# A change to a kernel

A Trainium2 kernel in raw Bass. Each change is traced through the code before it is run; then its result is given, and at the end why.

## The inputs

From the reference program:

~~~python
kernel_name = 'mk_gnn_ffn_d2_gnn_r8_1fa3ff'
~~~

The reference program's inputs, by name, type and shape:

~~~text
x: float32 [3750, 512]
src: int32 [60000]
dst: int32 [60000]
edge_type_8: int32 [60000]
edge_weight: float32 [60000]
L0_gnn_Wfc: float32 [8, 64, 512]
L0_gnn_Wa: float32 [8, 128]
L0_gnn_w1: float32 [256, 512]
L0_gnn_b1: float32 [256]
L0_gnn_w2: float32 [512, 256]
L0_gnn_b2: float32 [512]
L0_gnn_ln_g: float32 [512]
L0_gnn_ln_b: float32 [512]
L0_ffn_gate_weight: float32 [512, 16]
L0_ffn_w1: float32 [16, 512, 512]
L0_ffn_b1: float32 [16, 512]
L0_ffn_w2: float32 [16, 512, 512]
L0_ffn_b2: float32 [16, 512]
L1_gnn_W: float32 [512, 512]
L1_gnn_a_src: float32 [8, 64]
L1_gnn_a_dst: float32 [8, 64]
L1_gnn_et_emb: float32 [8, 8]
L1_gnn_ln_gamma: float32 [512]
L1_gnn_ln_beta: float32 [512]
L1_ffn_Wr: float32 [8, 512]
L1_ffn_br: float32 [8]
L1_ffn_W1: float32 [8, 512, 256]
L1_ffn_b1: float32 [8, 256]
L1_ffn_W2: float32 [8, 256, 512]
L1_ffn_b2: float32 [8, 512]
~~~

## The kernel

This version passes the check below. Parts that the changes do not touch are left out, as marked.

~~~python
from contextlib import ExitStack
import concourse.bass as bass
from concourse import mybir
F32 = mybir.dt.float32
BF16 = mybir.dt.bfloat16
I32 = mybir.dt.int32
ALU = mybir.AluOpType
ACT = mybir.ActivationFunctionType
AX = mybir.AxisListType.X
P = 128
N = 3750
D = 512
KC = D // P
NT = -(-N // P)
NPAD = NT * P
H, DH = 8, 64
E = 60000
CH = 16
GE = 256
J = GE // P
GC = 15
CL = GC * GE
EPAD = CH * CL
NG = EPAD // GE
NGR = -(-E // GE)
GS = 3
NB_PE = GC - GS
PHASES = 2
WIDE_PICK = 2 * GE
PB = NB_PE * GE // (PHASES * WIDE_PICK)
SR = PB * WIDE_PICK
PICKS = PHASES * CH * PB
SBT = 6
LEAD = 4
# ... lines 35 to 41 stand in the diff
STEPS_AT = (18, 20, 23, 26, 29)
BOUNDS_AT = (33, 36, 39, 42)
SPREADS_AT = tuple(range(2, 18, 2))
MODS_AT = tuple(m + 2 for m in SPREADS_AT)
Z_BEFORE = ((2, 5, 4, 5, 3), (2, 7, 3, 5, 3))
OH = 4
HT = NT // 2
STEPS = NGR + NT - 1
OPEN = 4
SCALE_BLOCK = 16
SCALE_RING = 64
SLOTS = 8
LOOK = NT - SLOTS
RING = LOOK + 5
WIDE = RING + 7
WIDE_FROM = 128
WIDE_GROUP = 104
HD = D // 2
GP = NG // 2
WORD = 256
PAD_DST = NPAD - 1
EPS = 1e-5
BIG = 1.0e30
TB = 3
NB = NT // TB
BT = TB * P
DFF0 = 256
E0 = 16
CAP = N // E0 * 2
Q0 = 4
PQ = CAP // Q0
E1, DFF1 = 8, 256
F1 = DFF1 // P
MT = (2 * N + E1 * (P - 1)) // P
NEVER = 9999.0
assert PB * PHASES * WIDE_PICK + GS * GE == CL and all(len(a) == GC + GS for a in TURNS_AT) and PB * PHASES <= 6 and HT * H <= P and HT * 2 == NT
assert NT % TB == 0 and MT % TB == 0 and NGR < WORD and GP <= P and J == 2 and PQ * Q0 == CAP and NG >= NGR and P * CH * GC * J == EPAD
class Chain:
    def __init__(self, eng, sem):
        self.eng, self.sem, self.base, self.k, self.i, self.per = eng, sem, 0, 0, None, 0
    def enter(self, i, per):
        self.base, self.k, self.i, self.per = self.base + self.k, 0, i, per
    def leave(self, rounds):
        assert self.k == self.per, (self.k, self.per)
        self.base, self.k, self.i = self.base + rounds * self.per, 0, None
    def __call__(self, ins):
        self.k += 1
        ins.then_inc(self.sem, 1)
        if self.i is None:
            self.eng.wait_ge(self.sem, self.base + self.k)
        else:
            self.eng.wait_ge(self.sem, self.i * self.per + (self.base + self.k))
def wait_here(eng, sem, value, passed):
    eng.wait_ge(sem, value)
    eng.sem_inc(passed, 1)
def bcast_last(ap, n):
    return ap.unsqueeze(len(ap.shape)).to_broadcast([*ap.shape, n])
class Core:
    pass
def setup(k):
    nc = k.nc
    with ExitStack() as ctx:
        sem = lambda n: nc.alloc_semaphore(name="setup_" + n)
        sb = lambda n, s, d: ctx.enter_context(nc.sbuf_tensor("setup_" + n, s, d))
        consts_ready, chain_sem, pool_chain = sem("consts_ready"), sem("chain"), sem("pool_chain")
        gate_i = sb("gate_i", [P, 1], I32)
        pmod_i = sb("pmod_i", [P, 2], I32)
        pmod = sb("pmod", [P, 2], F32)
        q7 = sb("q7", [P, P], F32)
        spread_at = sb("spread_at", [P, HT * H + P], F32)
        shifts = sb("shifts", [P, 30], I32)
        one_i = sb("one_i", [P, 30], I32)
        with nc.Block() as block:
            @block.gpsimd
            def _(pool):
                chain = Chain(pool, pool_chain)
                g = nc.gpsimd
                iota = lambda out, pattern, base=0, up=0: g.iota(out, pattern=pattern, base=base, channel_multiplier=up, allow_small_or_imprecise_dtypes=True)
                g.iota(gate_i[:, :], pattern=[[0, 1]], base=0, channel_multiplier=1)
                iota(k.steps[:, :], [[1, STEPS]])
# ... lines 122 to 160 left out
def front(k, name, layer, I, w_dram, a_src_dram, a_dst_dram):
    nc = k.nc
    slope = 0.01 if layer == 0 else 0.2
    with ExitStack() as ctx:
        sem = lambda n: nc.alloc_semaphore(name=name + n)
# ... lines 166 to 206 left out
        bn = sb("bn", [P, 2, SBT, 6], F32)
# ... lines 208 to 223 left out
        rows = sb("rows", [H, CH], F32)
# ... lines 225 to 227 left out
        x_padded, x_loaded = sem("x_padded"), [sem(f"x_loaded{b}") for b in range(NT // SBT)]
        lists_loaded, src_loaded, parts_ready, parts_stored = sem("lists_loaded"), sem("src_loaded"), sem("parts_ready"), sem("parts_stored")
        filled, table_filled, lasts_loaded, groups_ready, rows_gathered, inside_ready, next_ready, first_ready = (
            sem(n) for n in ("filled", "table_filled", "lasts_loaded", "groups_ready", "rows_gathered", "inside_ready", "next_ready", "first_ready"))
        ends_ready, ends_turned, compared, counted = sem("ends_ready"), sem("ends_turned"), sem("compared"), sem("counted")
        x_cleared, x_reloaded, sums_taken = sem("x_cleared"), sem("x_reloaded"), sem("sums_taken")
# ... lines 234 to 280 left out
        with nc.Block() as block:
            @block.sync
            def _(sp):
                def load_x(b):
                    rows = I["x"] if layer == 0 else k.x_rows
                    last = NT // SBT - 1
                    full = SBT - 1 if layer == 0 and b == last else SBT
                    sp.dma_start(k.x[:, b * SBT:b * SBT + full, :],
                                 rows[b * SBT * P:(b * SBT + full) * P, :].rearrange("(t p) d -> p t d", p=P)).then_inc(x_loaded[b], 16)
                    if layer == 0 and b == last:
                        sp.wait_ge(x_padded, 1)
                        sp.dma_start(k.x[0:N - (NT - 1) * P, NT - 1, :], rows[(NT - 1) * P:N, :]).then_inc(x_loaded[b], 16)
# ... lines 293 to 301 left out
                for b in range(2, NT // SBT):
                    load_x(b)
                if layer == 0:
# ... lines 305 to 309 left out
                    sp.dma_start(k.first_scores.rearrange("(p a r) h -> p a (r h)", p=P, a=5),
                                 fill.unsqueeze(1).to_broadcast([P, 5, (EPAD + NPAD) * H // P // 5])).then_inc(table_filled, 16)
                for c in range(CH):
                    rows = slice(c * H, (c + 1) * H)
                    if layer == 0:
                        sp.dma_start(wide[rows, :].bitcast(I32), I["dst_list"][c * CL:(c + 1) * CL + 2].partition_broadcast(H)).then_inc(wide_loaded, 16)
                    else:
                        sp.dma_start(wide[rows, 0:CL], I["weight_list"][c * CL:(c + 1) * CL].partition_broadcast(H)).then_inc(wide_loaded, 16)
                        sp.dma_start(e[rows, :].bitcast(I32), I["type_list"][c * CL:(c + 1) * CL].partition_broadcast(H)).then_inc(kinds_loaded, 16)
# ... lines 319 to 340 left out
                for n in range(Z0):
# ... lines 342 to 348 left out
            def _(pool):
# ... lines 350 to 370 left out
                if layer == 0:
                    pool.wait_ge(first_ready, 1)
                    pool.wait_ge(table_filled, 16)
# ... lines 374 to 381 left out
            def _(dve):
                v = nc.vector
                chain = Chain(dve, chain_sem)
                def stats(b):
                    dve.wait_ge(x_loaded[b], 32 if layer == 0 and b == NT // SBT - 1 else 16)
                    for j in range(SBT):
                        ins = v.bn_stats(bn[:, b % 2, j, :], k.x[:, b * SBT + j, :])
                    chain(ins)
                    for j in range(SBT):
                        ins = v.bn_aggr(k.mv[:, b * SBT + j, :], bn[:, b % 2, j, :])
                    ins.then_inc(var_ready, 1)
                def norm(b):
                    dve.wait_ge(std_ready, b + 1)
                    chain(v.reciprocal(k.rstd[:, b * SBT:(b + 1) * SBT], std[:, b * SBT:(b + 1) * SBT]))
                    for j in range(SBT):
                        n = b * SBT + j
# ... lines 398 to 429 left out
                for b in range(2, NT // SBT):
# ... lines 431 to 511 left out
                def between(m):
# ... lines 513 to 516 left out
                    if m == 0:
                        dve.wait_ge(table_filled, 16)
# ... lines 519 to 525 left out
                for u in range(2, min(Z0, ZS)):
                    dve.wait_ge(z_stored[u], 16 * len(range(u, Z0, ZS)))
# ... lines 528 to 549 left out
            def _(pe):
# ... lines 551 to 591 left out
                for n in range(Z0):
# ... lines 593 to 612 left out
                        nc.tensor.matmul(k.ps[4][:, 0:STEPS], k.ones[0:NT - 1, :], after_end[0:NT - 1, :], start=True, stop=True)
                        nc.tensor.matmul(k.ps[1][:, 0:NGR], k.ones[0:NT - 1, :], starts_by[0:NT - 1, 0:NGR], start=True, stop=True).then_inc(counted, 1)
                    if m == STEPS_AT[4] - 1:
                        pe.wait_ge(columns_ready, 1)
                        for j in range(J):
                            out = k.ps[(4, 1)[j]][:, 0:STEPS]
                            for a in range(2):
                                nc.tensor.matmul(out, dst_rows[:, a, j * P:(j + 1) * P], group_of[0:GP, a, :], start=(a == 0), stop=False)
                            mm = nc.tensor.matmul(out, k.ones[0:1, :], base_row[0:1, :], start=False, stop=True)
                        mm.then_inc(columns_made, 1)
                pe.wait_ge(table_ready, 1)
                parts = table[:, :, :, :].rearrange("p s (a t) h -> p s a (t h)", a=2)
                def turn_block(m):
                    kind, n = turn_order[m]
                    if kind == "g":
                        for j in range(J):
                            pe.wait_ge(gathered[n * J + j], 16 * CH)
                    else:
                        pe.wait_ge(d_loaded[n % DR], (n // DR + 1) * 32)
                    if m >= 1:
                        pe.wait_ge(turn_copied, m)
                    for j in range(J):
                        block_in = picked[:, picked_at(n, j)] if kind == "g" else g_d[:, n % DR, j, :]
                        mm = nc.tensor.transpose(k.ps[0][:, j * P:(j + 1) * P], block_in, k.ident[:, :])
                    mm.then_inc(turned, 1)
                for m in range(PICKS + 1):
                    if m < PICKS:
                        pe.wait_ge(onehot_ready, m + 1)
                        if m >= 2:
                            pe.wait_ge(mask_done, m - 1)
                        if m == (0 if Z0 > 2 else 1):
                            pe.wait_ge(z_copied, Z0)
                        for part in range(3):
                            for half in range(2):
                                mm = nc.tensor.matmul(k.ps[5 + m % 2][0:HT * H, :], parts[:, part, half, :], onehot[:, m % OH, half, :],
                                                      start=(part == 0 and half == 0), stop=(part == 2 and half == 1))
                        mm.then_inc(selected, 1)
                    side_work(m)
                    if m in turns_at:
                        turn_block(turn_order.index(turns_at[m]))
                    if m >= 1:
                        r, b = (m - 1) // PB, (m - 1) % PB
                        phase, c = r // CH, r % CH
                        pe.wait_ge(mask_done, m)
                        if phase == 1 and c == 0:
                            if b == 0:
                                if layer == 1:
                                    pe.wait_ge(mod_read, MP)
                                else:
                                    pe.wait_ge(columns_taken, J)
                            if b == PB - 1:
                                pe.wait_ge(sums_taken, 1)
                        at = HT * H - c * H
                        nc.tensor.matmul(sums[phase * PB + b], k.spread[0:HT * H, at:at + P], masked[0:HT * H, (m - 1) % 2, :],
                                         start=(c == 0), stop=(c == CH - 1)).then_inc(block_done, 1)
            @block.scalar
            def _(act):
                first = k.first_scores[0:EPAD].rearrange("(c g j p) h -> g j p c h", c=CH, g=GC, j=J)
                def root(b):
                    act.wait_ge(var_ready, b + 1)
                    nc.scalar.activation(std[:, b * SBT:(b + 1) * SBT], k.mv[:, b * SBT:(b + 1) * SBT, 1], ACT.Sqrt, bias=k.eps[:, 0:1]).then_inc(std_ready, 1)
                def load_dst(n):
                    for j in range(J):
                        act.dma_start(g_d[:, n % DR, j, :].rearrange("p (c h) -> p c h", c=CH), first[n, j]).then_inc(d_loaded[n % DR], 16)
                def take_scores(g):
                    w_ = len(group_tiles(g)) * P
                    act.wait_ge(scored, g + 1)
                    if g == 0:
                        act.wait_ge(wa_ready, 1)
                    if g >= 2:
                        act.wait_ge(s_turned, g - 1)
                    nc.scalar.copy(s_t[:, g % 2, 0:w_], k.ps[2 + g % 2][0:2 * H, 0:w_]).then_inc(s_taken, 1)
                root(0)
                for n in range(NT):
                    if n % SBT == 3 and n // SBT + 1 < NT // SBT:
                        root(n // SBT + 1)
                    act.wait_ge(hn_turned, n + 1)
                    nc.scalar.copy(k.x[:, n, :], k.ps[n % 2]).then_inc(hn_t_ready, 1)
                    if n >= LEAD and (n - LEAD) % SG == SG - 1:
                        take_scores((n - LEAD) // SG)
# ... lines 693 to 698 stand in the diff
                def take_sums(phase):
                    for b in range(PB):
                        act.wait_ge(block_done, ((phase + 1) * CH - 1) * PB + b + 1)
                        at = (phase * PB + b) * WIDE_PICK
                        nc.scalar.copy(e[:, at:at + WIDE_PICK], sums[phase * PB + b]).then_inc(sums_taken, 1)
                phase_end = CH * PB
                halfway = sum(m <= phase_end for m in turns_at)
                for m, (kind, n) in enumerate(turn_order):
                    if m == halfway:
                        take_sums(0)
                    if (kind, n) == ("d", 0):
                        act.wait_ge(scattered, 16 * NT)
                        for r in range(DR):
                            load_dst(r)
                    act.wait_ge(turned, m + 1)
                    out = d[:, block_cols(n)] if kind == "d" else e[:, block_cols(NB_PE + n)]
                    nc.scalar.copy(out, k.ps[0][:, 0:GE]).then_inc(turn_copied, 1)
                    if kind == "d" and n + DR < GC:
                        load_dst(n + DR)
                take_sums(1)
        PIECES = 5
        PW = CL // PIECES
        PT = PW // P
        av = k.alpha[:, :].rearrange("p (c g j h) -> p c g j h", c=CH, g=GC, j=J)
        TURNS = GC * J
        TG = 4
        TGS = -(-TURNS // TG)
        TR = 4
        turns_of = lambda u: range(u * TG, min(TURNS, (u + 1) * TG))
        backwards_of, values_of = (False, False, True, False, True), (0, 0, 1, 2, 1)
        ag = av.rearrange("p c g j h -> p (g j) c h")
        projected = lambda n: Z0 + sum(Z_BEFORE[layer][0:n + 1])
        def take_back(copy, u):
            own = turns_of(u)
            return copy(ag[:, own.start:own.stop, :, :], k.ps[2 + u % TR][:, 0:len(own) * P].rearrange("p (n c h) -> p n c h", c=CH, h=H))
        with nc.Block() as block:
# ... lines 735 to 747 stand in the diff
                    sp.wait_ge(bounds_stored, 16)
                sp.wait_ge(x_reloaded, 16 * (NT // SBT + (1 if layer == 0 else 0)))
                for u in range(ZS):
                    sp.wait_ge(z_stored[u], 16 * len(range(u, NT, ZS)))
            if layer == 0:
                @block.gpsimd
                def _(pool):
                    pool.wait_ge(z_ready, NT)
                    nc.gpsimd.memset(k.x[:, NT - 1, :], 0.0).then_inc(x_cleared, 1)
            @block.vector
            def _(dve):
                v = nc.vector
                chain = Chain(dve, scan_chain)
                turns = [0]
                def scan(out, vals, backwards):
                    step = -1 if backwards else 1
                    near, far = (NEXT, TO_LAST) if backwards else (PREV, TO_FIRST)
                    chain(v.tensor_tensor_scan(out[:, ::step], bounds[:, near, ::step], vals[:, ::step], -BIG, ALU.add, ALU.max))
                    end = out[:, 0:1] if backwards else out[:, CL - 1:CL]
                    v.tensor_scalar(cc[:, int(backwards), 0, :], k.chunk_sel[:, 1:CH + 1], end, None, ALU.mult).then_inc(to_pe, 1)
                    turns[0] += 1
                    dve.wait_ge(from_pe, turns[0])
                    cv = carry[:, 1:CH + 1]
                    chain(v.tensor_copy(rows[:, :], k.ps[0][0:H, CH:2 * CH]))
                    v.tensor_tensor_scan(cv[:, ::step], rows[:, ::step], k.ps[0][0:H, 0:CH][:, ::step], -BIG, ALU.add, ALU.max).then_inc(to_pe, 1)
                    turns[0] += 1
                    dve.wait_ge(from_pe, turns[0])
                    chain(v.tensor_tensor(back[:, :], k.ps[1][:, 0:CH], k.chunk_sel[:, 1:CH + 1], ALU.mult))
                    chain(v.tensor_reduce(init[:, :], back[:, :], AX, ALU.add))
                    return bounds[:, far, :]
                def scan_sum(out, vals):
                    chain(v.tensor_tensor_scan(out[:, :], flags[:, 0, :], vals[:, :], 0.0, ALU.mult, ALU.add))
                    v.tensor_scalar(cc[:, 2, 0, :], k.chunk_sel[:, 1:CH + 1], out[:, CL - 1:CL], None, ALU.mult).then_inc(to_pe, 1)
                    turns[0] += 1
                    dve.wait_ge(from_pe, turns[0])
                    chain(v.tensor_copy(rows[:, :], k.ps[0][0:H, CH:2 * CH]))
                    v.tensor_tensor_scan(carry_sum[:, 1:CH + 1], rows[:, :], k.ps[0][0:H, 0:CH], 0.0, ALU.mult, ALU.add).then_inc(to_pe, 1)
                    turns[0] += 1
                    dve.wait_ge(from_pe, turns[0])
                    chain(v.tensor_tensor(back[:, :], k.ps[1][:, 0:CH], k.chunk_sel[:, 1:CH + 1], ALU.mult))
                    chain(v.tensor_reduce(init[:, :], back[:, :], AX, ALU.add))
                    chain(v.scalar_tensor_tensor(out[:, :], flags[:, 1, :], init[:, 0:1], out[:, :], ALU.mult, ALU.add))
                if layer == 0:
                    dve.wait_ge(bounds_ready, 4)
                else:
                    dve.wait_ge(bounds_loaded, 16)
                v.tensor_copy(pen[:, 0:1], bounds[:, TO_FIRST, CL - 1:CL])
                v.memset(carry[:, :], -BIG)
                v.memset(carry_sum[:, :], 0.0)
                chain(v.tensor_copy(pen[:, 1:2], bounds[:, TO_LAST, 0:1]))
                for n in range(2):
                    v.tensor_scalar(cc[:, n, 1, :], k.chunk_sel[:, 1:CH + 1], pen[:, n:n + 1], None, ALU.mult)
                s_dst = spread_out
                far = scan(s_dst, d, False)
                chain(v.scalar_tensor_tensor(s_dst[:, :], far, init[:, 0:1], s_dst[:, :], ALU.add, ALU.max))
                chain(v.tensor_tensor(e[:, :], e[:, :], s_dst[:, :], ALU.add))
                chain(v.scalar_tensor_tensor(e[:, :], e[:, :], slope, e[:, :], ALU.mult, ALU.max))
                if layer == 1:
                    chain(v.tensor_tensor(e[:, :], e[:, :], wide[:, 0:CL], ALU.mult))
                    dve.sem_inc(wide_read, 1)
                upto = spread_out
                far = scan(upto, e, False)
                chain(v.scalar_tensor_tensor(upto[:, :], far, init[:, 0:1], upto[:, :], ALU.add, ALU.max))
                far = scan(d, upto, True)
                chain(v.scalar_tensor_tensor(d[:, :], far, init[:, 0:1], d[:, :], ALU.add, ALU.max))
                if layer == 1:
                    chain(v.tensor_scalar(d[:, :], d[:, :], 0.0, None, ALU.max))
                for n in range(PIECES):
                    at = slice(n * PW, (n + 1) * PW)
                    v.tensor_tensor(e[:, at], e[:, at], d[:, at], ALU.subtract).then_inc(to_act, 1)
                dve.wait_ge(flags_ready, 1)
                chain(v.tensor_copy(pen[:, 2:3], flags[:, 1, CL - 1:CL]))
                v.tensor_scalar(cc[:, 2, 1, :], k.chunk_sel[:, 1:CH + 1], pen[:, 2:3], None, ALU.mult)
                dve.wait_ge(from_act, PIECES)
                scan_sum(d, spread_out)
                total = spread_out
                far = scan(total, d, True)
                for n in range(PIECES):
                    at = slice(n * PW, (n + 1) * PW)
                    v.scalar_tensor_tensor(total[:, at], far[:, at], init[:, 0:1], total[:, at], ALU.add, ALU.max).then_inc(logs_in, 1)
# ... lines 828 to 836 left out
            def _(act):
# ... lines 838 to 841 left out
                done = [Z0]
# ... lines 843 to 871 left out
            def _(pe):
                for n in range(5):
                    for t in range(projected(n - 1) if n else Z0, projected(n)):
# ... lines 875 to 891 left out
def aggregate(k, name, layer):
    nc = k.nc
    with ExitStack() as ctx:
        sem = lambda n: nc.alloc_semaphore(name=name + n)
# ... lines 896 to 1072 left out
def finish_layer0(k, I):
    nc = k.nc
    name = "fin0_"
    with ExitStack() as ctx:
        sem = lambda n: nc.alloc_semaphore(name=name + n)
# ... lines 1078 to 1103 left out
        with nc.Block() as block:
            @block.sync
            def _(sp):
# ... lines 1107 to 1112 left out
                tiles = lambda rows, n: rows.rearrange("(i j p) d -> i p j d", j=TB, p=P)[n]
# ... lines 1114 to 1272 left out
def finish_layer1(k, I):
    nc = k.nc
    name = "fin1_"
    with ExitStack() as ctx:
        sem = lambda n: nc.alloc_semaphore(name=name + n)
# ... lines 1278 to 1291 left out
        with nc.Block() as block:
            @block.sync
            def _(sp):
# ... lines 1295 to 1297 left out
                blocks = lambda rows: rows.rearrange("(i j p) d -> i p j d", j=TB, p=P)
# ... lines 1299 to 1368 left out
def choose_tokens(k, I):
    nc = k.nc
    name = "choose_"
    with ExitStack() as ctx:
        sem = lambda n: nc.alloc_semaphore(name=name + n)
# ... lines 1374 to 1533 left out
def experts0(k, I):
# ... lines 1535 to 1538 left out
    with ExitStack() as ctx:
        sem = lambda n: nc.alloc_semaphore(name=name + n)
# ... lines 1541 to 1733 left out
def route1(k, I):
    nc = k.nc
    name = "route1_"
    with ExitStack() as ctx:
        sem = lambda n: nc.alloc_semaphore(name=name + n)
# ... lines 1739 to 1904 left out
def experts1(k, I):
    nc = k.nc
    name = "exp1_"
    with ExitStack() as ctx:
        sem = lambda n: nc.alloc_semaphore(name=name + n)
# ... lines 1910 to 2068 left out
        k.before = sb("before", [P, P], F32)
# ... lines 2070 to 2106 left out
        for layer in range(2):
# ... lines 2108 to 2121 left out
def kernel(**inputs):
# ... lines 2123 to 2127 left out
    pad = lambda v, fill: np.concatenate([v, np.full(EPAD - E, fill, v.dtype)])
# ... lines 2129 to 2131 left out
    arrays = {
        "x": a["x"],
        "src_groups": by_group(src), "src_chunks": by_chunk(src), "dst_rows": dst.reshape(NG, GE), "dst_lasts": dst.reshape(NG, GE)[:, -1],
        "dst_list": np.concatenate([np.full(1, -1, dst.dtype), dst, np.full(1, -1, dst.dtype)]),
# ... lines 2136 to 2152 left out
    I = {n: nc.dram_tensor("in_" + n, v.shape, mb.dt.from_np(v.dtype), kind="ExternalInput").ap() for n, v in arrays.items()}
# ... lines 2154 to 2157 left out
~~~

## The check

Each version is built for the chip and then run in the instruction-level simulator with its race detector on. The run must end, and the outputs must be finite and agree with the reference within bounds. A version can fail by a data race, a semaphore race, a deadlock, NaN or inf, wrong values, a read of memory that it has not written, or a refusal by the build. The simulator fills memory that was never written with NaN and refuses most reads of bytes that still belong to an earlier tile. The race detector takes semaphore waits and drains, with what follows from them, as order. Queue order serves between TensorE's matmuls and transposes, except in the row-tile case below; on another engine it does not order a compute instruction's write after an earlier compute instruction's read, whatever the distance. It also counts as data races, when nothing orders them, two engines on one PSUM bank and 32-partition quadrant, reads included; two matmuls from different row tiles of one tiling mode into one bank and quadrant; and two Pool instructions in which different Q7 cores both read or both write the same 16 partitions, the cores being counted from each operand's start partition. A wait on an engine's compute instruction covers its earlier compute instructions. Most reads of SBUF or PSUM bytes last written under another tensor's name are refused, padding included.

## Change 1, to the kernel above

~~~diff
--- before.py
+++ after.py
@@ -35,7 +35,7 @@
 HNS = 4
 DR = 5
 ZS = 4
-Z0 = 2
+Z0 = 8
 TURNS_AT = ({**{50 + 3 * n: ("d", n) for n in range(GC - 3)}, 86: ("d", 12), 92: ("d", 13), 94: ("d", 14), 30: ("g", 0), 70: ("g", 1), 89: ("g", 2)},
             {**{30 + 3 * n: ("d", n) for n in range(GC - 3)}, 70: ("d", 12), 73: ("d", 13), 91: ("d", 14), 47: ("g", 0), 67: ("g", 1), 88: ("g", 2)})
 PICKS_BEFORE = (1, 0)
@@ -693,6 +693,8 @@
                 for g in range((NT - LEAD) // SG, NSG):
                     take_scores(g)
                 for n in range(Z0):
+                    if layer == 0 and n == 2:
+                        act.wait_ge(table_filled, 16)
                     take_z(act, n)
                 if layer == 1:
                     act.wait_ge(mod_read, MP)
@@ -735,13 +737,16 @@
             @block.sync
             def _(sp):
                 rows = I["x"] if layer == 0 else k.x_rows
+                def reload(b):
+                    full = SBT - 1 if layer == 0 and b == NT // SBT - 1 else SBT
+                    sp.dma_start(k.x[:, b * SBT:b * SBT + full, :],
+                                 rows[b * SBT * P:(b * SBT + full) * P, :].rearrange("(t p) d -> p t d", p=P)).then_inc(x_reloaded, 16)
+                for b in range(Z0 // SBT):
+                    reload(b)
                 for n in range(Z0, NT):
                     store_z(sp, n)
                     if n % SBT == SBT - 1:
-                        b = n // SBT
-                        full = SBT - 1 if layer == 0 and n == NT - 1 else SBT
-                        sp.dma_start(k.x[:, b * SBT:b * SBT + full, :],
-                                     rows[b * SBT * P:(b * SBT + full) * P, :].rearrange("(t p) d -> p t d", p=P)).then_inc(x_reloaded, 16)
+                        reload(n // SBT)
                 if layer == 0:
                     sp.wait_ge(x_cleared, 1)
                     sp.dma_start(k.x[0:N - (NT - 1) * P, NT - 1, :], rows[(NT - 1) * P:N, :]).then_inc(x_reloaded, 16)
~~~

### Trace

1. The hunks in order.
   - Constant `Z0` goes from 2 to 8. It sets the trip counts of SP's, PE's and Act's `for n in range(Z0)` in `front`'s first block, DVE's waits on `z_stored[2]` and `z_stored[3]`, PE's `z_copied` wait, and `projected`, `done` and the second block's store loop.
   - Act gains `act.wait_ge(table_filled, 16)` before `take_z(act, 2)` in layer 0.
   - SP's second block gets `reload(b)`, called for `range(Z0 // SBT)` at the start and then at each `n % SBT == SBT - 1`. It touches `k.x`, `rows` and `x_reloaded`.

2. Constants: N = 3750 gives NT = 30, with SBT = 6 and ZS = 4. Z0 // SBT = 1. Tiles 0 to 7 are projected in the first block, tiles 8 to 29 in the second.

3. Is the number of reloads still right? Before, n ran from 2 to 29 and reloaded at n = 5, 11, 17, 23, 29, which is five DMAs. Now `reload(0)` comes first, and n from 8 to 29 reloads at 11, 17, 23, 29, which is four more. The layer 0 remainder DMA makes six. The wait is `16 * (NT // SBT + 1)` = 96 in layer 0 and 80 in layer 1. Both totals match. Without the new call block 0 would be missed and the wait would never be met; the call closes that.

4. Are the reload slices unchanged? Inside `reload`, b = 4 in layer 0 gives `full` = 5, so tiles 24 to 28 are loaded and tile 29 is left for the memset and the partial DMA. In the old code the same choice used `n == NT - 1`, and n = 29 gives b = 4, so the two tests agree. `reload(0)` writes tiles 0 to 5.

5. Does `reload(0)` overwrite tiles that a projection still reads? Tiles 0 to 5 hold the transposed `hn` written by Act's `nc.scalar.copy(k.x[:, n, :], ...)`. Their projections are in PE's first-block loop over range(8). PE then executes `pe.wait_ge(z_copied, Z0)`, which with Z0 = 8 comes at m = 0, so all eight products were finished and copied before any pick. The second block starts after the first has ended on all engines. Score matmuls of these tiles precede in PE order, and Act's `take_scores` waits on `scored`. DVE's norm writes precede the transposes that `hn_turned` counts. All accesses to those bytes lie behind the first block.

6. Does `reload(1)` harm tiles 6 and 7, projected early? It runs at n = 11 after `store_z(sp, 11)`, which follows tile 11's projection. PE projects in order, so tiles 8 to 11 have been read by then. Tiles 6 and 7 were read in block one. No reader is left.

7. Does the second block's schedule run past 30? Layer 0: `projected` gives 8 + 2 = 10, then 15, 19, 24, 27. Layer 1 gives 10, 17, 20, 25, 28. Both stay at or below NT = 30, with three or two tiles left over. Act starts from `done = [Z0]` = 8 and PE from `Z0`, and the store loop starts at 8, so the starting points agree. Pool's `z_ready` wait of NT counts all 30 and is independent of the split.

8. The z ring. Slots follow n modulo 4, as `len(range(u, NT, ZS))` shows. With Z0 = 8 each slot is used twice in block one: 0 and 4, 1 and 5, 2 and 6, 3 and 7. Reuse at n = 4 needs the store of n = 0. `take_z` is defined among lines left out. It already serves reuse up to n = 29 in the second block, and `z_stored` is one semaphore per slot, so the per-slot count 16, 32 applies equally here. The final waits for u = 0 and 1 are 16 * 8 = 128 and for u = 2 and 3 are 16 * 7 = 112, unaffected.

9. Slots 2 and 3 are new in block one. Who else uses those bytes? DVE has `for u in range(2, min(Z0, ZS))`, formerly empty, now u = 2, 3 with values 16 * len(range(2, 8, 4)) = 32 and 16 * len(range(3, 8, 4)) = 32. This fits slots that share bytes with a later DVE buffer, both stores having landed before the reuse. The layer 0 table fill reads `fill`, and the new Act wait precedes n = 2, the first write to slot 2. If `fill` lies in those slots, the write after read is ordered for n = 2 and, by Act's queue and the same wait, for n = 3. `table_filled` gets 16 from one printed DMA, and the Trainium skill says only the full 16 shows that a DMA finished; the value matches.

10. Can the new wait deadlock? SP issues the fill after `load_x(2..4)`. These wait only on `x_padded` in the last one. The wait for the `fill` contents is in lines left out, but DVE or Pool produces that early: DVE's `between(0)` and Pool's scatter already wait on `table_filled`. Act reaches `take_z(2)` after finishing all hn copies and scores, so nothing printed before the fill depends on Act's later work.

11. Can the ring stall? Act's n = 4 needs SP's store of n = 0, issued after SP's lines 319 to 340, which are left out. PE waits for `z_copied` >= 8 before pick 0. If SP waited there on a pick result, the cycle would close. The printed part of SP before it holds list loads. Act's load of d and the turns come after `take_z`, and DVE's new waits stand before its pick work, needing Act, PE and SP. No printed wait closes a cycle.

12. PSUM. The picks use `k.ps[5 + m % 2]`. For Z0 = 2 the wait was at m = 1; for Z0 > 2 it moves to m = 0 ahead of bank 5, through the existing conditional. `side_work(0)`, the turns in bank 0 and the sums all follow it on PE. `take_scores` reads banks 2 and 3 before `take_z` on Act. The z banks for n = 2 to 7 are in lines left out, so a conflict with a DVE read of an earlier transpose cannot be tested.

13. Block one stores of z now include slots 0 to 3 before SP proceeds. The second block waits `z_stored` totals at its end, and no intermediate wait in print depends on Z0 = 2.

14. Weighing. Counts of reloads, stores and projections agree, and the conditionals on Z0 handle values above 2. The riskiest new access is Act's write to z slot 2 beside the layer 0 fill DMA, closed by `act.wait_ge(table_filled, 16)`; next is `reload(0)`, closed by PE's `z_copied` wait and the block end. The remaining doubt is in unseen PSUM banks and SP waits. The forecast is a pass.

Verdict before the run: it passes the check (chance of passing: 71 in 100).

### Result

The version passed the check. It also gave the right result on a Trainium2 chip.

## Why change 1 passed

A near version failed with a data race:

~~~text
RaceCondition: Single-core race (core 0)
WRITE(front0_z) without proper synchronization with prior op READ(front0_z) that updates front0_table_filled to 16, but this WRITE only waited on front0_table_filled >= 0. The prior op is SDMA packets on HWDGE queue of SP (qSPDynamicHW) engines 0,1,2,3,4,5,6,7,8,9,10,11,12,13,14,15 (#14 on engine 0).
Prior Instruction I-139 :  SP DMACopy wait:S[front0_filled]>=1 out=[dt.float32@first_scores_set:[[816, 640], [1, 1], [1, 816]]] in=[dt.float32@front0_z_set:[[1024, 128], [0, 5], [1, 816]]] queue=qSPDynamicHW mode=Copy oob_is_err=True cce_op=AluOpType.bypass single_packet=False ant_dge_precooked=False  update:S[front0_table_filled]+=16
[cut]
~~~

From that version to this one:

~~~diff
--- before.py
+++ after.py
@@ -694,4 +694,6 @@
                     take_scores(g)
                 for n in range(Z0):
+                    if layer == 0 and n == 2:
+                        act.wait_ge(table_filled, 16)
                     take_z(act, n)
                 if layer == 1:
@@ -736,11 +738,14 @@
             def _(sp):
                 rows = I["x"] if layer == 0 else k.x_rows
+                def reload(b):
+                    full = SBT - 1 if layer == 0 and b == NT // SBT - 1 else SBT
+                    sp.dma_start(k.x[:, b * SBT:b * SBT + full, :],
+                                 rows[b * SBT * P:(b * SBT + full) * P, :].rearrange("(t p) d -> p t d", p=P)).then_inc(x_reloaded, 16)
+                for b in range(Z0 // SBT):
+                    reload(b)
                 for n in range(Z0, NT):
                     store_z(sp, n)
                     if n % SBT == SBT - 1:
-                        b = n // SBT
-                        full = SBT - 1 if layer == 0 and n == NT - 1 else SBT
-                        sp.dma_start(k.x[:, b * SBT:b * SBT + full, :],
-                                     rows[b * SBT * P:(b * SBT + full) * P, :].rearrange("(t p) d -> p t d", p=P)).then_inc(x_reloaded, 16)
+                        reload(n // SBT)
                 if layer == 0:
                     sp.wait_ge(x_cleared, 1)
~~~

The edit could break most easily in layer 0, at `take_z(act, 2)`. With `Z0 = 8`, Act writes z slots 2 and 3 in the first block, while SP's table fill may still be reading `fill`. The message shows that `fill` lies in `front0_z`: its `in=` operand is `front0_z_set`, 816 float32 per partition, repeated 5 times. Its update is `front0_table_filled` += 16.

The near version lacked `act.wait_ge(table_filled, 16)`. The detector reported a WRITE(front0_z) that "only waited on front0_table_filled >= 0". The writing instruction is cut from the message; it is likely Act's copy for n = 2. With `Z0 = 2` that loop stopped at n = 1, so this write did not occur there. The rule comes from the message and the DMA page: a buffer that a DMA reads may be overwritten once the writer has waited for its full count of 16.

The reload had to be kept as well. Starting at n = 8 skips n = 5, and `for b in range(Z0 // SBT)` restores block 0. Without it `x_reloaded` would stop at 80 against 96 in layer 0, and at 64 against 80 in layer 1. SP would then hang. That second fault of the near version was not run, because the race came first.

The trace in hindsight. The forecast was right. Step 9 decided it: the fill's source in the z ring, and the new wait before n = 2. It put the overlap as a condition, which the message confirms for `front0_z`; the exact slot layout is still not printed. Step 3 rightly found the count that `reload(0)` restores. Steps 6, 8, 10, 11 and 12 rested partly on left-out lines: `store_z`, `take_z`, the fill's own wait, SP's stores and the z banks. The message supplies the fill's wait, `front0_filled` >= 1. The pass settles for the checker the doubts about a closed cycle in step 11 and a bank conflict in step 12, and the chip run gave the right result.

To carry over. When a raised loop bound moves writes to ring slots into an earlier block, check which DMA still reads those bytes there and wait for its full count. Also recount any DMA that an index condition in the shortened later loop used to issue.
